# Rework of the semaphore protocol in the GNN kernel: slot credits in the three epilogues, per-slot load semaphores, the accumulator's clear and the index-copy wait

A Trainium2 kernel in raw Bass, reviewed for correctness before it was run.

## The reference

~~~python
import numpy as np
import jax
import jax.numpy as jnp
def _softmax(x, axis=-1):
    return jax.nn.softmax(x, axis=axis)
def _gelu(x):
    return jax.nn.gelu(x, approximate=True)
def _silu(x):
    return jax.nn.silu(x)
def _sigmoid(x):
    return jax.nn.sigmoid(x)
def _layernorm(x, axis=-1, eps=1e-05):
    m = jnp.mean(x, axis=axis, keepdims=True)
    v = jnp.var(x, axis=axis, keepdims=True)
    return (x - m) / jnp.sqrt(v + eps)
def _scatter_add(tgt, idx, src, axis=0):
    return tgt.at[idx].add(src)
def _segment_sum(src, seg, n):
    return jax.ops.segment_sum(src, seg, n)
kernel_name = 'mk_gnn_resnorm_d2_gnn_r8_460da1'
def setup_inputs(seed: int=0):
    np.random.seed(seed)
    _w = jnp.asarray
    def _rec_inputs():
        import jax
        import jax.numpy as jnp
        _gk = jax.random.key(seed)
        x = -0.000202 + 1 * jax.random.normal(jax.random.fold_in(_gk, 1), (12500, 64), jnp.float32)
        src = jax.random.randint(jax.random.fold_in(_gk, 2), (400000,), 0, 12500, jnp.int32)
        dst = jnp.minimum((12500 * jax.random.uniform(jax.random.fold_in(_gk, 3), (400000,)) ** 2.0).astype(jnp.int32), 99999)
        _o = jnp.argsort(dst, stable=True)
        src = src[_o]
        dst = dst[_o]
        edge_attr_3 = jax.random.uniform(jax.random.fold_in(_gk, 12), (400000, 3), jnp.float32, 0.0, 1)
        return (x, src, dst, edge_attr_3)
    x, src, dst, edge_attr_3 = _rec_inputs()
    def _L0_gnn_setup():
        import jax, jax.numpy as jnp
        import numpy as np
        N_NODES = 12500
        N_EDGES = 125000
        IN_DIM = 64
        OUT_DIM = 64
        ATTR_DIM = 3
        K = 3
        EPS = 1e-14
        def _gmm_conv(x, src, dst, edge_attr, g, mu, sigma, root_w, bias):
            E = edge_attr.shape[0]
            diff = edge_attr[:, None, :] - mu[None, :, :]
            gauss = jnp.exp(jnp.sum(-0.5 * diff * diff / (EPS + sigma[None] ** 2), axis=-1))
            xj = x[src] @ g
            msg = jnp.einsum('eko,ek->eo', xj.reshape(E, K, OUT_DIM), gauss)
            summed = jax.ops.segment_sum(msg, dst, num_segments=N_NODES)
            cnt = jax.ops.segment_sum(jnp.ones((E,), x.dtype), dst, num_segments=N_NODES)
            aggr = summed / jnp.maximum(cnt, 1.0)[:, None]
            return aggr + x @ root_w + bias
        key = jax.random.key(seed)
        ks = jax.random.split(key, 8)
        x = jax.random.normal(ks[0], (N_NODES, IN_DIM), dtype=jnp.float32)
        edge_index = jax.random.randint(ks[1], (2, N_EDGES), 0, N_NODES, dtype=jnp.int64)
        edge_attr = jax.random.uniform(ks[2], (N_EDGES, ATTR_DIM), dtype=jnp.float32)
        g = jax.random.normal(ks[3], (IN_DIM, K * OUT_DIM), dtype=jnp.float32) / np.sqrt(IN_DIM)
        mu = jax.random.normal(ks[4], (K, ATTR_DIM), dtype=jnp.float32) * 0.5
        sigma = jnp.ones((K, ATTR_DIM), dtype=jnp.float32)
        root_w = jax.random.normal(ks[5], (IN_DIM, OUT_DIM), dtype=jnp.float32) / np.sqrt(IN_DIM)
        bias = jnp.zeros((OUT_DIM,), dtype=jnp.float32)
        return {'x': x, 'edge_index': edge_index, 'edge_attr': edge_attr, 'g': g, 'mu': mu, 'sigma': sigma, 'root_w': root_w, 'bias': bias}
    _L0_gnn_all = _L0_gnn_setup()
    _L0_gnn_in = {k: v for k, v in _L0_gnn_all.items() if k in ('g', 'mu', 'sigma', 'root_w', 'bias')}
    del _L0_gnn_all
    def _L1_gnn_setup():
        import jax, jax.numpy as jnp
        import numpy as np
        N_NODES = 12500
        N_EDGES = 200000
        IN_F, HID_F, OUT_F = (64, 64, 64)
        def _sage_conv(h, W_self, W_neigh, b, edge_src, edge_dst, n_nodes):
            msg = h[edge_src]
            nbr_sum = jax.ops.segment_sum(msg, edge_dst, num_segments=n_nodes)
            deg = jax.ops.segment_sum(jnp.ones((edge_dst.shape[0],), h.dtype), edge_dst, num_segments=n_nodes)
            nbr_mean = nbr_sum / jnp.maximum(deg, 1.0)[:, None]
            return h @ W_self + nbr_mean @ W_neigh + b
        key = jax.random.key(seed)
        ks = jax.random.split(key, 9)
        s = 1.0 / np.sqrt(IN_F)
        return {'feats': jax.random.normal(ks[0], (N_NODES, IN_F), jnp.float32), 'W_self1': jax.random.normal(ks[1], (IN_F, HID_F), jnp.float32) * s, 'W_neigh1': jax.random.normal(ks[2], (IN_F, HID_F), jnp.float32) * s, 'b1': jax.random.normal(ks[3], (HID_F,), jnp.float32) * s, 'W_self2': jax.random.normal(ks[4], (HID_F, OUT_F), jnp.float32) * s, 'W_neigh2': jax.random.normal(ks[5], (HID_F, OUT_F), jnp.float32) * s, 'b2': jax.random.normal(ks[6], (OUT_F,), jnp.float32) * s, 'edge_src': jax.random.randint(ks[7], (N_EDGES,), 0, N_NODES, jnp.int64), 'edge_dst': jax.random.randint(ks[8], (N_EDGES,), 0, N_NODES, jnp.int64)}
    _L1_gnn_all = _L1_gnn_setup()
    _L1_gnn_in = {k: v for k, v in _L1_gnn_all.items() if k in ('W_self1', 'W_neigh1', 'b1', 'W_self2', 'W_neigh2', 'b2')}
    del _L1_gnn_all
    return {'x': x, 'src': src, 'dst': dst, 'edge_attr_3': edge_attr_3, 'L0_gnn_g': _L0_gnn_in['g'], 'L0_gnn_mu': _L0_gnn_in['mu'], 'L0_gnn_sigma': _L0_gnn_in['sigma'], 'L0_gnn_root_w': _L0_gnn_in['root_w'], 'L0_gnn_bias': _L0_gnn_in['bias'], 'L1_gnn_W_self1': _L1_gnn_in['W_self1'], 'L1_gnn_W_neigh1': _L1_gnn_in['W_neigh1'], 'L1_gnn_b1': _L1_gnn_in['b1'], 'L1_gnn_W_self2': _L1_gnn_in['W_self2'], 'L1_gnn_W_neigh2': _L1_gnn_in['W_neigh2'], 'L1_gnn_b2': _L1_gnn_in['b2']}
def reference(x, src, dst, edge_attr_3, L0_gnn_g, L0_gnn_mu, L0_gnn_sigma, L0_gnn_root_w, L0_gnn_bias, L1_gnn_W_self1, L1_gnn_W_neigh1, L1_gnn_b1, L1_gnn_W_self2, L1_gnn_W_neigh2, L1_gnn_b2):
    import jax
    import jax.numpy as jnp
    def _L0_gnn_ref(x, edge_index, edge_attr, g, mu, sigma, root_w, bias):
        import jax, jax.numpy as jnp
        import numpy as np
        N_NODES = 12500
        N_EDGES = 125000
        IN_DIM = 64
        OUT_DIM = 64
        ATTR_DIM = 3
        K = 3
        EPS = 1e-14
        def _gmm_conv(x, src, dst, edge_attr, g, mu, sigma, root_w, bias):
            E = edge_attr.shape[0]
            diff = edge_attr[:, None, :] - mu[None, :, :]
            gauss = jnp.exp(jnp.sum(-0.5 * diff * diff / (EPS + sigma[None] ** 2), axis=-1))
            xj = x[src] @ g
            msg = jnp.einsum('eko,ek->eo', xj.reshape(E, K, OUT_DIM), gauss)
            summed = jax.ops.segment_sum(msg, dst, num_segments=N_NODES)
            cnt = jax.ops.segment_sum(jnp.ones((E,), x.dtype), dst, num_segments=N_NODES)
            aggr = summed / jnp.maximum(cnt, 1.0)[:, None]
            return aggr + x @ root_w + bias
        src, dst = (edge_index[0], edge_index[1])
        h = x
        out = _gmm_conv(x, src, dst, edge_attr, g, mu, sigma, root_w, bias)
        return jax.nn.silu(out + h)
    def _L1_gnn_ref(feats, W_self1, W_neigh1, b1, W_self2, W_neigh2, b2, edge_src, edge_dst):
        import jax, jax.numpy as jnp
        import numpy as np
        N_NODES = 12500
        N_EDGES = 200000
        IN_F, HID_F, OUT_F = (64, 64, 64)
        def _sage_conv(h, W_self, W_neigh, b, edge_src, edge_dst, n_nodes):
            msg = h[edge_src]
            nbr_sum = jax.ops.segment_sum(msg, edge_dst, num_segments=n_nodes)
            deg = jax.ops.segment_sum(jnp.ones((edge_dst.shape[0],), h.dtype), edge_dst, num_segments=n_nodes)
            nbr_mean = nbr_sum / jnp.maximum(deg, 1.0)[:, None]
            return h @ W_self + nbr_mean @ W_neigh + b
        n = feats.shape[0]
        h = _sage_conv(feats, W_self1, W_neigh1, b1, edge_src, edge_dst, n)
        h = jax.nn.relu(h)
        return _sage_conv(h, W_self2, W_neigh2, b2, edge_src, edge_dst, n)
    edge_index = jnp.stack([src, dst])
    x = _layernorm(x + _L0_gnn_ref(x, edge_index, edge_attr_3, L0_gnn_g, L0_gnn_mu, L0_gnn_sigma, L0_gnn_root_w, L0_gnn_bias), axis=-1)
    x = _layernorm(x + _L1_gnn_ref(x, L1_gnn_W_self1, L1_gnn_W_neigh1, L1_gnn_b1, L1_gnn_W_self2, L1_gnn_W_neigh2, L1_gnn_b2, src, dst), axis=-1)
    return x
_drawn_inputs = setup_inputs
def setup_inputs(seed=0):
    import zlib
    import numpy as np
    out = dict(_drawn_inputs(seed))
    spreads = {'L0_gnn_sigma': (1.0, 0.2), 'L0_gnn_bias': (0.0, 0.1)}
    factors = {}
    for name, (base, spread) in spreads.items():
        noise = np.random.default_rng([zlib.crc32(name.encode()), seed]).standard_normal(out[name].shape)
        drawn = base * np.exp(spread * noise) if base else spread * noise
        out[name] = jnp.asarray(drawn.astype(out[name].dtype))
    for name, factor in factors.items():
        out[name] = (out[name] * factor).astype(out[name].dtype)
    return out
~~~

## The kernel before

This version passed the check below.

~~~python
from contextlib import ExitStack
import concourse.bass as bass
from concourse import mybir
F32 = mybir.dt.float32
I32 = mybir.dt.int32
ALU = mybir.AluOpType
ACT = mybir.ActivationFunctionType
AX_X = mybir.AxisListType.X
P = 128
D = 64
K = 3
A = 3
TN = 125
LN_EPS = 1e-5
SIGMA_EPS = 1e-14
def gnn_kernel(nc, x, src, dst, attr, g, mu, sigma, root_w, bias, w_self1, w_neigh1, b1,
               w_self2, w_neigh2, b2, out):
    N = x.shape[0]
    E = src.shape[0]
    NT = N // TN
    NB = E // P
    CH = 125
    BC = NB // CH
    SB = 5
    NS = BC // SB
    GT = 4
    NG = NT // GT
    assert NT * TN == N and NB * P == E and CH * BC == NB and NS * SB == BC and NG * GT == NT
    AW = K * D + 1
    table1 = nc.dram_tensor("table_x1", [N, D], F32).ap()
    table2 = nc.dram_tensor("table_h", [N, D], F32).ap()
    with ExitStack() as ctx:
        def sb(name, shape, dt=F32):
            return ctx.enter_context(nc.sbuf_tensor(name, shape, dt))
        def ps(name, shape):
            return ctx.enter_context(nc.psum_tensor(name, shape, F32))
        def sem(name):
            return ctx.enter_context(nc.semaphore(name))
        src_col = sb("src_col", [P, NB], I32)
        dst_col = sb("dst_col", [P, NB])
        w_col = sb("w_col", [P, K, NB])
        acc = sb("acc", [P, NT, AW])
        gath = sb("gath", [P, 2, BC, D])
        wgath = sb("wgath", [P, BC, AW])
        onehot = sb("onehot", [P, NS, SB, P])
        idx = sb("idx", [P, 2, BC], I32)
        local = sb("local", [P, BC])
        acc_flat = acc[:].rearrange("p t a -> p (t a)")
        attr_nat = acc_flat[0:CH, 0:A * BC * P].rearrange("p (e a) -> p e a", a=A)
        w_nat = acc_flat[0:CH, A * BC * P:2 * A * BC * P].rearrange("p (k e) -> p k e", k=K)
        dst_nat = wgath[:].rearrange("p b a -> p (b a)")[0:CH, 0:BC * P]
        src_nat = gath[:].rearrange("p s b d -> p (s b d)")[0:CH, 0:BC * P]
        sq_nat = onehot[:].rearrange("p n b c -> p (n b c)")[0:CH, 0:BC * P]
        assert 2 * A * BC * P <= NT * AW and BC * P <= BC * AW
        musig = sb("musig", [P, 2, K * A])
        consts = sb("consts", [P, 4, K * A])
        iota = sb("iota", [P, P])
        pidx = sb("pidx", [P, 1])
        ident = sb("ident", [P, P])
        later = sb("later", [P, P])
        tile_base = sb("tile_base", [P, NT])
        span = sb("span", [P, 2])
        spi = sb("spi", [P, 2], I32)
        sq_t = sb("sq_t", [P, 2])
        fix = sb("fix", [P, 2])
        win = sb("win", [P, 2])
        win_tab = sb("win_tab", [1, 3, P], I32)
        cat = sb("cat", [P, 2, GT, 2 * P])
        catT = sb("catT", [P, 2, 2, GT, TN])
        bias_t = sb("bias_t", [P, 3, D])
        w0 = sb("w0", [P, 2, D])
        w1 = sb("w1", [P, D])
        w2 = sb("w2", [P, D])
        rcount = sb("rcount", [P, NT])
        stat = sb("stat", [P, 4, NT])
        eps_t = sb("eps_t", [P, 1])
        sums = ps("sums", [P, 512])
        ptr = [[ps(f"ptr{s}{h}", [P, 512]) for h in range(2)] for s in range(2)]
        pout = [ps(f"pout{s}", [P, 512]) for s in range(2)]
        s_load = sem("s_load")
        s_src = sem("s_src")
        s_attr = sem("s_attr")
        s_const = sem("s_const")
        s_pre = sem("s_pre")
        s_sq = sem("s_sq")
        s_wexp = sem("s_wexp")
        s_nat = [sem(f"s_nat{f}") for f in range(5)]
        s_tr = sem("s_tr")
        s_evv = sem("s_evv")
        s_eva = sem("s_eva")
        s_wt = sem("s_wt")
        s_wp = sem("s_wp")
        s_tab = sem("s_tab")
        s_v = sem("s_v")
        s_table = sem("s_table")
        passes = []
        for p in range(3):
            passes.append({k: sem(f"s{p}_{k}") for k in (
                "idx", "gath0", "gath1", "gfree", "wg", "local", "oh", "ohused", "added", "zero", "done")})
        epis = []
        for p in range(3):
            epis.append({k: sem(f"e{p}_{k}") for k in (
                "x", "cata", "catv", "tr", "eva", "evv", "mm", "z", "keep", "fin", "finv", "fina", "seq")})
        s_out = sem("s_out")
        s_tick = sem("s_tick")
        block = ctx.enter_context(nc.Block())
        FIELDS = 5
        EV = [(k, min(4, BC - k)) for k in range(0, BC, 4)]
        evs = [(f, k, m) for f in range(FIELDS) for k, m in EV]
        nats = [src_nat, dst_nat] + [w_nat[:, k, :] for k in range(K)]
        cols = [src_col[:], dst_col[:]] + [w_col[:, k, :] for k in range(K)]
        banks = [ptr[0][0], ptr[0][1], ptr[1][0], ptr[1][1]]
        def pairs(eng, n, body):
            with eng.Fori(0, n // 2, 1) as i:
                body(i * 2, 0, i)
                body(i * 2 + 1, 1, i)
            if n % 2:
                body(n - 1, 0, n // 2)
        tables = [x, table1, table2]
        def evacuate(eng, n, f, k, m, done):
            eng.wait_ge(s_tr, n + 1)
            o = cols[f].rearrange("p (q k) -> p k q", k=BC)[:, k:k + m, :]
            i = banks[n % 4][:, 0:m * CH].rearrange("p (k q) -> p k q", k=m)
            (eng.copy if eng is nc.scalar else eng.tensor_copy)(o, i).then_inc(done, 1)
        def epilogue_act(act, n):
            e = epis[n]
            last = 2 * D if n == 0 else 0
            def group(c, s, i):
                if n:
                    own = 0 if n == 1 else 2 * D
                    act.wait_ge(passes[n]["done"], 1)
                    act.wait_ge(e["tr"], c)
                    act.copy(cat[0:TN, s, :, 0:D],
                             acc[0:TN, bass.ds(c * GT, GT), own:own + D]).then_inc(e["cata"], 1)
                act.wait_ge(e["tr"], c + 1 + 1)
                act.copy(catT[:, s, 0], ptr[s][0][:, 0:GT * TN].rearrange("p (t q) -> p t q", t=GT)).then_inc(e["eva"], 1)
                if n == 0:
                    act.wait_ge(e["catv"], c + 1)
                    act.copy(acc[0:TN, bass.ds(c * GT, GT), D:2 * D],
                             cat[0:TN, s, :, 3 * D:4 * D]).then_inc(e["keep"], 1)
            pairs(act, NG, group)
            f = acc[0:TN, :, :]
            if n == 0:
                act.wait_ge(e["finv"], 1)
                act.activation(f[:, :, 2 * D:3 * D], f[:, :, 0:D], ACT.Silu).then_inc(e["fina"], 1)
            if n != 1:
                act.wait_ge(e["finv"], 2)
                act.activation(f[:, :, D:2 * D], f[:, :, 0:D], ACT.Square).then_inc(e["fina"], 1)
                act.wait_ge(e["finv"], 3)
                act.activation(stat[0:TN, 2, :], stat[0:TN, 1, :], ACT.Sqrt, bias=eps_t[0:TN, :],
                               scale=1.0 / D).then_inc(e["fina"], 1)
        def epilogue_dve(dve, n, link):
            e, m = epis[n], passes[n]
            if n == 0:
                link(nc.vector.tensor_scalar(rcount[0:TN, :], acc[0:TN, :, K * D], 1.0, None, ALU.max))
                link(nc.vector.reciprocal(rcount[0:TN, :], rcount[0:TN, :]))
            for _ in range(1):
                dve.sem_inc(e["tr"], 1)
            dve.sem_inc(e["z"], 1)
            dve.sem_inc(e["keep"], 1)
            def group(c, s, i):
                rc = rcount[0:TN, bass.ds(c * GT, GT)]
                dve.wait_ge(e["tr"], c)
                if n == 0:
                    nc.vector.tensor_tensor(cat[0:TN, s, :, 0:K * D], acc[0:TN, bass.ds(c * GT, GT), 0:K * D],
                                            rc[:, :, None].broadcast_to([TN, GT, K * D]), ALU.mult).then_inc(e["catv"], 1)
                    dve.wait_ge(e["tr"], c + 1 + 1)
                    nc.vector.tensor_copy(catT[:, s, 1], ptr[s][1][:, 0:GT * TN].rearrange("p (t q) -> p t q", t=GT)).then_inc(e["evv"], 1)
                else:
                    nc.vector.tensor_tensor(cat[0:TN, s, :, D:2 * D], acc[0:TN, bass.ds(c * GT, GT), D:2 * D],
                                            rc[:, :, None].broadcast_to([TN, GT, D]), ALU.mult).then_inc(e["catv"], 1)
                dve.wait_ge(e["mm"], c + 1)
                slot = (0, 2 * D, D)[n]
                o = acc[0:TN, bass.ds(c * GT, GT), slot:slot + D]
                nc.vector.tensor_tensor(o, pout[s][0:TN, 0:GT * D].rearrange("p (t d) -> p t d", t=GT),
                                        bias_t[0:TN, n, None, :].broadcast_to([TN, GT, D]), ALU.add).then_inc(e["z"], 1)
            pairs(dve, NG, group)
            f = acc[0:TN, :, :]
            a, b, c = (f[:, :, j * D:(j + 1) * D] for j in range(3))
            dve.wait_ge(e["z"], NG + 1)
            if n == 1:
                nc.vector.tensor_scalar(c, c, 0.0, None, ALU.max).then_inc(e["fin"], 1)
                dve.wait_ge(e["fin"], 1)
                return
            if n == 0:
                dve.wait_ge(e["keep"], NG + 1)
                nc.vector.tensor_tensor(a, a, b, ALU.add).then_inc(e["finv"], 1)
                dve.wait_ge(e["fina"], 1)
                link(nc.vector.tensor_tensor(a, b, c, ALU.add))
            else:
                link(nc.vector.tensor_tensor(a, a, b, ALU.add))
                dve.sem_inc(e["finv"], 1)
            link(nc.vector.tensor_reduce(stat[0:TN, 0, :], a, AX_X, ALU.add))
            link(nc.vector.tensor_scalar(stat[0:TN, 0, :], stat[0:TN, 0, :], 1.0 / D, None, ALU.mult))
            nc.vector.tensor_tensor(a, a, stat[0:TN, 0, :, None].broadcast_to([TN, NT, D]), ALU.subtract).then_inc(e["finv"], 1)
            dve.wait_ge(e["fina"], 2 if n == 0 else 1)
            dve.wait_ge(e["finv"], 2)
            nc.vector.tensor_reduce(stat[0:TN, 1, :], b, AX_X, ALU.add).then_inc(e["finv"], 1)
            dve.wait_ge(e["fina"], 3 if n == 0 else 2)
            link(nc.vector.reciprocal(stat[0:TN, 3, :], stat[0:TN, 2, :]))
            nc.vector.tensor_tensor(a, a, stat[0:TN, 3, :, None].broadcast_to([TN, NT, D]), ALU.mult).then_inc(e["fin"], 1)
        @block.sync
        def _(sp):
            nat = lambda a: a.rearrange("(q e) -> q e", q=CH)
            sp.dma_start(dst_nat.bitcast(I32), nat(dst)).then_inc(s_load, 16)
            sp.dma_start(attr_nat.rearrange("p e a -> p (e a)"),
                         attr.rearrange("(q e) a -> q (e a)", q=CH)).then_inc(s_attr, 16)
            sp.dma_start(src_nat.bitcast(I32), nat(src)).then_inc(s_src, 16)
            for h in range(2):
                sp.dma_start(w0[h * D:(h + 1) * D, 0, :], g[:, h * D:(h + 1) * D]).then_inc(s_wt, 16)
            sp.dma_start(w0[0:D, 1, :], g[:, 2 * D:3 * D]).then_inc(s_wt, 16)
            sp.dma_start(w0[D:P, 1, :], root_w).then_inc(s_wt, 16)
            for t, a, b in ((w1, w_self1, w_neigh1), (w2, w_self2, w_neigh2)):
                sp.dma_start(t[0:D, :], a).then_inc(s_wt, 16)
                sp.dma_start(t[D:P, :], b).then_inc(s_wt, 16)
            xg = x.rearrange("(t p) d -> p t d", p=TN)
            e = epis[0]
            def load_x(c, s, i):
                sp.wait_ge(e["x"], c * 16)
                sp.wait_ge(e["tr"], c)
                sp.wait_ge(e["keep"], c)
                sp.dma_start(cat[0:TN, s, :, 3 * D:4 * D],
                             xg[:, bass.ds(c * GT, GT), :]).then_inc(e["x"], 16)
            pairs(sp, NG, load_x)
            sp.wait_ge(epis[0]["fin"], 1)
            sp.dma_start(table1.rearrange("(t p) d -> p t d", p=TN), acc[0:TN, :, 0:D]).then_inc(s_table, 16)
            sp.wait_ge(epis[1]["fin"], 1)
            sp.dma_start(table2.rearrange("(t p) d -> p t d", p=TN), acc[0:TN, :, 2 * D:3 * D]).then_inc(s_table, 16)
            sp.wait_ge(epis[2]["fin"], 1)
            sp.dma_start(out.rearrange("(t p) d -> p t d", p=TN), acc[0:TN, :, 0:D]).then_inc(s_out, 16)
            sp.wait_ge(s_out, 16)
        @block.gpsimd
        def _(pool):
            nc.gpsimd.iota(iota[:], pattern=[[1, P]], base=0, channel_multiplier=0,
                           allow_small_or_imprecise_dtypes=True).then_inc(s_const, 1)
            nc.gpsimd.iota(pidx[:], pattern=[[1, 1]], base=0, channel_multiplier=1,
                           allow_small_or_imprecise_dtypes=True).then_inc(s_const, 1)
            nc.gpsimd.iota(tile_base[:], pattern=[[TN, NT]], base=0, channel_multiplier=0,
                           allow_small_or_imprecise_dtypes=True).then_inc(s_const, 1)
            pool.wait_ge(s_const, 3)
            for n, m in enumerate(passes):
                if n:
                    pool.wait_ge(s_table, 16 * n)
                def gather(c, s, i):
                    pool.wait_ge(m["idx"], c + 1)
                    pool.sem_inc(s_tick, 1)
                    pool.wait_ge(m["gfree"], c + 1)
                    pool.sem_inc(s_tick, 1)
                    for b in range(BC):
                        pool.indirect_dma_start(
                            out=gath[:, s, b, :], out_offset=None, in_=tables[n],
                            in_offset=bass.IndirectOffsetOnAxis(ap=idx[:, s, b:b + 1], axis=0),
                        ).then_inc(m[f"gath{s}"], 16)
                pairs(pool, CH, gather)
        @block.scalar
        def _(act):
            act.dma_start(musig[:, 0, :], mu.rearrange("k a -> (k a)").partition_broadcast(P)).then_inc(s_pre, 16)
            act.dma_start(musig[:, 1, :], sigma.rearrange("k a -> (k a)").partition_broadcast(P)).then_inc(s_pre, 16)
            for j, b in enumerate((bias, b1, b2)):
                act.dma_start(bias_t[:, j, :], b.partition_broadcast(P)).then_inc(s_wt, 16)
            act.wait_ge(s_attr, 16)
            act.wait_ge(s_v, 1)
            for j in range(K * A):
                if j:
                    act.wait_ge(s_sq, 2 * j)
                act.activation(sq_nat, attr_nat[:, :, j % A], ACT.Square,
                               bias=consts[0:CH, 0, j:j + 1]).then_inc(s_sq, 1)
            act.wait_ge(s_sq, 2 * K * A)
            for k in range(K):
                act.activation(w_nat[:, k, :], w_nat[:, k, :], ACT.Exp).then_inc(s_nat[2 + k], 1)
            for n, (f, k, m) in enumerate(evs):
                if n % 2:
                    evacuate(act, n, f, k, m, s_eva)
            act.wait_ge(s_evv, (len(evs) + 1) // 2)
            act.wait_ge(s_eva, len(evs) // 2)
            for n, m in enumerate(passes):
                def copy_idx(c, s, i):
                    act.wait_ge(m[f"gath{s}"], 16 * BC * i)
                    act.copy(idx[:, s, :], src_col[:, bass.ds(c * BC, BC)]).then_inc(m["idx"], 1)
                pairs(act, CH, copy_idx)
                epilogue_act(act, n)
        @block.tensor
        def _(pe):
            pe.wait_ge(s_v, 4)
            for n, (f, k, m) in enumerate(evs):
                if k == 0:
                    pe.wait_ge(s_nat[f], 1)
                if n >= 4:
                    pe.wait_ge(s_eva if n % 2 else s_evv, (n - 4) // 2 + 1)
                for j in range(m):
                    t = pe.transpose(banks[n % 4][:, j * CH:(j + 1) * CH],
                                     nats[f][:, (k + j) * P:(k + j + 1) * P], ident[0:CH, 0:CH])
                t.then_inc(s_tr, 1)
            pe.wait_ge(s_wp, 1)
            for j, (c, r) in enumerate(((0, ident), (1, ident), (1, later))):
                t = pe.matmul(sums[0:1, j * P:j * P + CH], win[0:CH, c:c + 1], r[0:CH, 0:CH], start=True, stop=True)
            t.then_inc(s_wp, 1)
            pe.wait_ge(s_tab, 1)
            for n, m in enumerate(passes):
                width = AW if n == 0 else D
                def chunk(c, s, i):
                    many = pe.value_load(win_tab[0:1, 1, bass.ds(c, 1)], min_val=1, max_val=NT)
                    before = pe.value_load(win_tab[0:1, 2, bass.ds(c, 1)], min_val=0, max_val=NT * CH)
                    with pe.Fori(0, many, 1) as w:
                        k = before + w
                        if n:
                            pe.wait_ge(m[f"gath{s}"], 16 * BC * (i + 1))
                        pe.wait_ge(m["added"], k)
                        for t in range(NS):
                            if n == 0:
                                pe.wait_ge(m["wg"], c * NS + t + 1)
                            pe.wait_ge(m["oh"], k * NS + t + 1)
                            for b in range(SB):
                                moving = wgath[:, t * SB + b, :] if n == 0 else gath[:, s, t * SB + b, :]
                                mm = pe.matmul(sums[0:TN, 0:width], onehot[:, t, b, 0:TN], moving,
                                               start=(t == 0 and b == 0), stop=(t == NS - 1 and b == SB - 1))
                            mm.then_inc(m["ohused"], 1)
                pairs(pe, CH, chunk)
                e = epis[n]
                pe.wait_ge(s_wt, 16 * 11)
                weights = [[w0[:, 0, :], w0[:, 1, :]], [w1[:]], [w2[:]]][n]
                def group(c, s, i):
                    if n:
                        pe.wait_ge(e["cata"], c + 1)
                    else:
                        pe.wait_ge(e["x"], (c + 1) * 16)
                    pe.wait_ge(e["catv"], c + 1)
                    for h in range(len(weights)):
                        for t in range(GT):
                            mm = pe.transpose(ptr[s][h][:, t * TN:(t + 1) * TN],
                                              cat[0:TN, s, t, h * P:(h + 1) * P], ident[0:TN, 0:TN])
                    mm.then_inc(e["tr"], 1)
                    pe.wait_ge(e["eva"], c + 1)
                    if n == 0:
                        pe.wait_ge(e["evv"], c + 1)
                    pe.wait_ge(e["z"], c)
                    for t in range(GT):
                        for h in range(len(weights)):
                            mm = pe.matmul(pout[s][0:TN, t * D:(t + 1) * D], catT[:, s, h, t, :], weights[h],
                                           start=(h == 0), stop=(h == len(weights) - 1))
                    mm.then_inc(e["mm"], 1)
                pairs(pe, NG, group)
        @block.vector
        def _(dve):
            chain = [0]
            def link(ins):
                chain[0] += 1
                ins.then_inc(s_v, 1)
                dve.wait_ge(s_v, chain[0])
            def bc(ap, dims):
                return ap.broadcast_to(dims)
            dve.wait_ge(s_pre, 32)
            link(nc.vector.tensor_scalar(consts[:, 0, :], musig[:, 0, :], -1.0, None, ALU.mult))
            link(nc.vector.tensor_tensor(consts[:, 1, :], musig[:, 1, :], musig[:, 1, :], ALU.mult))
            dve.wait_ge(s_const, 3)
            nc.vector.tensor_scalar(consts[:, 2, :], consts[:, 1, :], SIGMA_EPS, -2.0, ALU.add, ALU.mult)
            nc.vector.memset(eps_t[:], LN_EPS)
            link(nc.vector.tensor_scalar(ident[:], iota[:], pidx[:, 0:1], None, ALU.is_equal))
            nc.vector.reciprocal(consts[:, 3, :], consts[:, 2, :])
            link(nc.vector.tensor_scalar(later[:], iota[:], pidx[:, 0:1], None, ALU.is_gt))
            dve.wait_ge(s_load, 16)
            nc.vector.tensor_copy(dst_nat, dst_nat.bitcast(I32)).then_inc(s_nat[1], 1)
            dve.wait_ge(s_src, 16)
            nc.vector.tensor_copy(src_nat, src_nat.bitcast(I32)).then_inc(s_nat[0], 1)
            for j in range(K * A):
                k, a = divmod(j, A)
                dve.wait_ge(s_sq, 2 * j + 1)
                if a == 0:
                    nc.vector.tensor_scalar(w_nat[:, k, :], sq_nat, consts[0:CH, 3, j:j + 1], None,
                                            ALU.mult).then_inc(s_sq, 1)
                else:
                    nc.vector.scalar_tensor_tensor(w_nat[:, k, :], sq_nat, consts[0:CH, 3, j:j + 1],
                                                   w_nat[:, k, :], ALU.mult, ALU.add).then_inc(s_sq, 1)
            dve.wait_ge(s_nat[1], 1)
            nc.vector.tensor_reduce(span[0:CH, 0:1], dst_nat, AX_X, ALU.min)
            link(nc.vector.tensor_reduce(span[0:CH, 1:2], dst_nat, AX_X, ALU.max))
            link(nc.vector.tensor_scalar(sq_t[0:CH], span[0:CH], 1.0 / TN, None, ALU.mult))
            link(nc.vector.tensor_copy(spi[0:CH], sq_t[0:CH]))
            link(nc.vector.tensor_copy(sq_t[0:CH], spi[0:CH]))
            for _ in range(1):
                link(nc.vector.scalar_tensor_tensor(fix[0:CH], sq_t[0:CH], float(TN), span[0:CH], ALU.mult, ALU.is_gt))
                link(nc.vector.tensor_tensor(sq_t[0:CH], sq_t[0:CH], fix[0:CH], ALU.subtract))
                link(nc.vector.tensor_scalar(fix[0:CH], sq_t[0:CH], float(TN), float(TN), ALU.mult, ALU.add))
                link(nc.vector.tensor_tensor(fix[0:CH], fix[0:CH], span[0:CH], ALU.is_le))
                link(nc.vector.tensor_tensor(sq_t[0:CH], sq_t[0:CH], fix[0:CH], ALU.add))
            link(nc.vector.tensor_copy(win[0:CH, 0:1], sq_t[0:CH, 0:1]))
            link(nc.vector.tensor_tensor(win[0:CH, 1:2], sq_t[0:CH, 1:2], sq_t[0:CH, 0:1], ALU.subtract))
            nc.vector.tensor_scalar(win[0:CH, 1:2], win[0:CH, 1:2], 1.0, None, ALU.add).then_inc(s_wp, 1)
            for n, (f, k, m) in enumerate(evs):
                if n % 2 == 0:
                    evacuate(dve, n, f, k, m, s_evv)
            dve.wait_ge(s_wp, 2)
            nc.vector.tensor_copy(win_tab[0:1, :, 0:CH], sums[0:1, 0:3 * P].rearrange("o (j c) -> o j c", j=3)[:, :, 0:CH]).then_inc(s_tab, 1)
            dve.wait_ge(s_tab, 1)
            dve.wait_ge(s_evv, (len(evs) + 1) // 2)
            dve.wait_ge(s_eva, len(evs) // 2)
            for n, m in enumerate(passes):
                lo, width = (0, AW) if n == 0 else (D, D)
                if n == 0:
                    nc.vector.memset(wgath[:, :, K * D:AW], 1.0)
                for _ in range(2):
                    dve.sem_inc(m["gfree"], 1)
                nc.vector.memset(acc[0:TN, :, lo:lo + width], 0.0).then_inc(m["zero"], 1)
                dve.wait_ge(m["zero"], 1)
                def chunk(c, s, i):
                    first = dve.value_load(win_tab[0:1, 0, bass.ds(c, 1)], min_val=0, max_val=NT - 1)
                    many = dve.value_load(win_tab[0:1, 1, bass.ds(c, 1)], min_val=1, max_val=NT)
                    before = dve.value_load(win_tab[0:1, 2, bass.ds(c, 1)], min_val=0, max_val=NT * CH)
                    if n == 0:
                        dve.wait_ge(m[f"gath{s}"], 16 * BC * (i + 1))
                        for t in range(NS):
                            sl = slice(t * SB, (t + 1) * SB)
                            w = w_col[:, :, bass.ds(c * BC + t * SB, SB)].rearrange("p k b -> p b k")
                            wg = nc.vector.tensor_tensor(
                                wgath[:, sl, 0:K * D].rearrange("p b (k d) -> p b k d", k=K),
                                gath[:, s, sl, :][:, :, None, :].broadcast_to([P, SB, K, D]),
                                w[:, :, :, None].broadcast_to([P, SB, K, D]), ALU.mult)
                            wg.then_inc(m["wg"], 1)
                        dve.wait_ge(m["wg"], NS * (c + 1))
                        dve.sem_inc(m["gfree"], 1)
                    with dve.Fori(0, many, 1) as w:
                        k = before + w
                        tile = nc.s_assert_within(first + w, 0, NT - 1,
                                                  skip_runtime_bounds_check_because="first + many <= NT")
                        nc.vector.tensor_scalar(local[:], dst_col[:, bass.ds(c * BC, BC)],
                                                tile_base[:, bass.ds(tile, 1)], None,
                                                ALU.subtract).then_inc(m["local"], 1)
                        dve.wait_ge(m["local"], k + 1)
                        for t in range(NS):
                            nc.vector.tensor_tensor(
                                onehot[:, t, :, 0:TN],
                                iota[:, None, 0:TN].broadcast_to([P, SB, TN]),
                                local[:, t * SB:(t + 1) * SB, None].broadcast_to([P, SB, TN]),
                                ALU.is_equal).then_inc(m["oh"], 1)
                        dve.wait_ge(m["ohused"], NS * (k + 1))
                        a = acc[0:TN, bass.ds(tile, 1), lo:lo + width].rearrange("p t d -> p (t d)")
                        nc.vector.tensor_tensor(a, sums[0:TN, 0:width], a, ALU.add).then_inc(m["added"], 1)
                    if n:
                        dve.wait_ge(m["added"], before + many)
                        dve.sem_inc(m["gfree"], 1)
                pairs(dve, CH, chunk)
                total = dve.value_load(win_tab[0:1, 2, CH - 1:CH], min_val=0, max_val=NT * CH) + \
                    dve.value_load(win_tab[0:1, 1, CH - 1:CH], min_val=1, max_val=NT)
                dve.wait_ge(m["added"], total)
                dve.sem_inc(m["done"], 1)
                epilogue_dve(dve, n, link)
_INS = ["x", "src", "dst", "edge_attr_3", "L0_gnn_g", "L0_gnn_mu", "L0_gnn_sigma", "L0_gnn_root_w", "L0_gnn_bias",
        "L1_gnn_W_self1", "L1_gnn_W_neigh1", "L1_gnn_b1", "L1_gnn_W_self2", "L1_gnn_W_neigh2", "L1_gnn_b2"]
def kernel(**inputs):
    import numpy as np
    import concourse.bacc as bacc
    from concourse.bass_utils import run_bass_kernel_spmd
    nc = bacc.Bacc("TRN2", target_bir_lowering=False, num_devices=1)
    arrays, args = {}, []
    for name in _INS:
        a = np.ascontiguousarray(inputs[name])
        arrays[f"in_{name}"] = a
        args.append(nc.dram_tensor(f"in_{name}", a.shape, mybir.dt.from_np(a.dtype), kind="ExternalInput").ap())
    shape = arrays["in_x"].shape
    args.append(nc.dram_tensor("out", shape, F32, kind="ExternalOutput").ap())
    gnn_kernel(nc, *args)
    r = run_bass_kernel_spmd(nc, [arrays], core_ids=[0])
    return r.results[0]["out"]
~~~

## The change

The change makes the double-buffer bookkeeping uniform. The epilogue semaphores `tr`, `z` and `keep` start with two credits, one per slot, and every wait on them counts from there. Loads of `x` in the first epilogue get one semaphore per slot, so two loads can be in flight. The clear of `acc` becomes the first increment of `added`, which replaces the separate `zero` semaphore, and the index copy waits on the same `gfree` credit as the gathers.

~~~diff
--- before.py
+++ after.py
@@ -95,13 +95,13 @@
         s_table = sem("s_table")
         passes = []
         for p in range(3):
             passes.append({k: sem(f"s{p}_{k}") for k in (
-                "idx", "gath0", "gath1", "gfree", "wg", "local", "oh", "ohused", "added", "zero", "done")})
+                "idx", "gath0", "gath1", "gfree", "wg", "local", "oh", "ohused", "added", "done")})
         epis = []
         for p in range(3):
             epis.append({k: sem(f"e{p}_{k}") for k in (
-                "x", "cata", "catv", "tr", "eva", "evv", "mm", "z", "keep", "fin", "finv", "fina", "seq")})
+                "x0", "x1", "cata", "catv", "tr", "eva", "evv", "mm", "z", "keep", "fin", "finv", "fina", "seq")})
         s_out = sem("s_out")
         s_tick = sem("s_tick")
         block = ctx.enter_context(nc.Block())
         FIELDS = 5
@@ -128,12 +128,12 @@
             def group(c, s, i):
                 if n:
                     own = 0 if n == 1 else 2 * D
                     act.wait_ge(passes[n]["done"], 1)
-                    act.wait_ge(e["tr"], c)
+                    act.wait_ge(e["tr"], c + 1)
                     act.copy(cat[0:TN, s, :, 0:D],
                              acc[0:TN, bass.ds(c * GT, GT), own:own + D]).then_inc(e["cata"], 1)
-                act.wait_ge(e["tr"], c + 1 + 1)
+                act.wait_ge(e["tr"], c + 3)
                 act.copy(catT[:, s, 0], ptr[s][0][:, 0:GT * TN].rearrange("p (t q) -> p t q", t=GT)).then_inc(e["eva"], 1)
                 if n == 0:
                     act.wait_ge(e["catv"], c + 1)
                     act.copy(acc[0:TN, bass.ds(c * GT, GT), D:2 * D],
@@ -153,19 +153,17 @@
             e, m = epis[n], passes[n]
             if n == 0:
                 link(nc.vector.tensor_scalar(rcount[0:TN, :], acc[0:TN, :, K * D], 1.0, None, ALU.max))
                 link(nc.vector.reciprocal(rcount[0:TN, :], rcount[0:TN, :]))
-            for _ in range(1):
-                dve.sem_inc(e["tr"], 1)
-            dve.sem_inc(e["z"], 1)
-            dve.sem_inc(e["keep"], 1)
+            for free in ("tr", "z", "keep"):
+                dve.sem_inc(e[free], 2)
             def group(c, s, i):
                 rc = rcount[0:TN, bass.ds(c * GT, GT)]
-                dve.wait_ge(e["tr"], c)
+                dve.wait_ge(e["tr"], c + 1)
                 if n == 0:
                     nc.vector.tensor_tensor(cat[0:TN, s, :, 0:K * D], acc[0:TN, bass.ds(c * GT, GT), 0:K * D],
                                             rc[:, :, None].broadcast_to([TN, GT, K * D]), ALU.mult).then_inc(e["catv"], 1)
-                    dve.wait_ge(e["tr"], c + 1 + 1)
+                    dve.wait_ge(e["tr"], c + 3)
                     nc.vector.tensor_copy(catT[:, s, 1], ptr[s][1][:, 0:GT * TN].rearrange("p (t q) -> p t q", t=GT)).then_inc(e["evv"], 1)
                 else:
                     nc.vector.tensor_tensor(cat[0:TN, s, :, D:2 * D], acc[0:TN, bass.ds(c * GT, GT), D:2 * D],
                                             rc[:, :, None].broadcast_to([TN, GT, D]), ALU.mult).then_inc(e["catv"], 1)
@@ -176,15 +174,15 @@
                                         bias_t[0:TN, n, None, :].broadcast_to([TN, GT, D]), ALU.add).then_inc(e["z"], 1)
             pairs(dve, NG, group)
             f = acc[0:TN, :, :]
             a, b, c = (f[:, :, j * D:(j + 1) * D] for j in range(3))
-            dve.wait_ge(e["z"], NG + 1)
+            dve.wait_ge(e["z"], NG + 2)
             if n == 1:
                 nc.vector.tensor_scalar(c, c, 0.0, None, ALU.max).then_inc(e["fin"], 1)
                 dve.wait_ge(e["fin"], 1)
                 return
             if n == 0:
-                dve.wait_ge(e["keep"], NG + 1)
+                dve.wait_ge(e["keep"], NG + 2)
                 nc.vector.tensor_tensor(a, a, b, ALU.add).then_inc(e["finv"], 1)
                 dve.wait_ge(e["fina"], 1)
                 link(nc.vector.tensor_tensor(a, b, c, ALU.add))
             else:
@@ -215,13 +213,12 @@
                 sp.dma_start(t[D:P, :], b).then_inc(s_wt, 16)
             xg = x.rearrange("(t p) d -> p t d", p=TN)
             e = epis[0]
             def load_x(c, s, i):
-                sp.wait_ge(e["x"], c * 16)
-                sp.wait_ge(e["tr"], c)
-                sp.wait_ge(e["keep"], c)
+                sp.wait_ge(e["tr"], c + 1)
+                sp.wait_ge(e["keep"], c + 1)
                 sp.dma_start(cat[0:TN, s, :, 3 * D:4 * D],
-                             xg[:, bass.ds(c * GT, GT), :]).then_inc(e["x"], 16)
+                             xg[:, bass.ds(c * GT, GT), :]).then_inc(e[f"x{s}"], 16)
             pairs(sp, NG, load_x)
             sp.wait_ge(epis[0]["fin"], 1)
             sp.dma_start(table1.rearrange("(t p) d -> p t d", p=TN), acc[0:TN, :, 0:D]).then_inc(s_table, 16)
             sp.wait_ge(epis[1]["fin"], 1)
@@ -274,9 +271,9 @@
             act.wait_ge(s_evv, (len(evs) + 1) // 2)
             act.wait_ge(s_eva, len(evs) // 2)
             for n, m in enumerate(passes):
                 def copy_idx(c, s, i):
-                    act.wait_ge(m[f"gath{s}"], 16 * BC * i)
+                    act.wait_ge(m["gfree"], c + 1)
                     act.copy(idx[:, s, :], src_col[:, bass.ds(c * BC, BC)]).then_inc(m["idx"], 1)
                 pairs(act, CH, copy_idx)
                 epilogue_act(act, n)
         @block.tensor
@@ -304,9 +301,9 @@
                     with pe.Fori(0, many, 1) as w:
                         k = before + w
                         if n:
                             pe.wait_ge(m[f"gath{s}"], 16 * BC * (i + 1))
-                        pe.wait_ge(m["added"], k)
+                        pe.wait_ge(m["added"], k + 1)
                         for t in range(NS):
                             if n == 0:
                                 pe.wait_ge(m["wg"], c * NS + t + 1)
                             pe.wait_ge(m["oh"], k * NS + t + 1)
@@ -322,9 +319,9 @@
                 def group(c, s, i):
                     if n:
                         pe.wait_ge(e["cata"], c + 1)
                     else:
-                        pe.wait_ge(e["x"], (c + 1) * 16)
+                        pe.wait_ge(e[f"x{s}"], 16 * (i + 1))
                     pe.wait_ge(e["catv"], c + 1)
                     for h in range(len(weights)):
                         for t in range(GT):
                             mm = pe.transpose(ptr[s][h][:, t * TN:(t + 1) * TN],
@@ -332,9 +329,9 @@
                     mm.then_inc(e["tr"], 1)
                     pe.wait_ge(e["eva"], c + 1)
                     if n == 0:
                         pe.wait_ge(e["evv"], c + 1)
-                    pe.wait_ge(e["z"], c)
+                    pe.wait_ge(e["z"], c + 1)
                     for t in range(GT):
                         for h in range(len(weights)):
                             mm = pe.matmul(pout[s][0:TN, t * D:(t + 1) * D], catT[:, s, h, t, :], weights[h],
                                            start=(h == 0), stop=(h == len(weights) - 1))
@@ -399,10 +396,9 @@
                 if n == 0:
                     nc.vector.memset(wgath[:, :, K * D:AW], 1.0)
                 for _ in range(2):
                     dve.sem_inc(m["gfree"], 1)
-                nc.vector.memset(acc[0:TN, :, lo:lo + width], 0.0).then_inc(m["zero"], 1)
-                dve.wait_ge(m["zero"], 1)
+                nc.vector.memset(acc[0:TN, :, lo:lo + width], 0.0).then_inc(m["added"], 1)
                 def chunk(c, s, i):
                     first = dve.value_load(win_tab[0:1, 0, bass.ds(c, 1)], min_val=0, max_val=NT - 1)
                     many = dve.value_load(win_tab[0:1, 1, bass.ds(c, 1)], min_val=1, max_val=NT)
                     before = dve.value_load(win_tab[0:1, 2, bass.ds(c, 1)], min_val=0, max_val=NT * CH)
@@ -432,17 +428,18 @@
                                 iota[:, None, 0:TN].broadcast_to([P, SB, TN]),
                                 local[:, t * SB:(t + 1) * SB, None].broadcast_to([P, SB, TN]),
                                 ALU.is_equal).then_inc(m["oh"], 1)
                         dve.wait_ge(m["ohused"], NS * (k + 1))
+                        dve.wait_ge(m["added"], k + 1)
                         a = acc[0:TN, bass.ds(tile, 1), lo:lo + width].rearrange("p t d -> p (t d)")
                         nc.vector.tensor_tensor(a, sums[0:TN, 0:width], a, ALU.add).then_inc(m["added"], 1)
                     if n:
-                        dve.wait_ge(m["added"], before + many)
+                        dve.wait_ge(m["added"], before + many + 1)
                         dve.sem_inc(m["gfree"], 1)
                 pairs(dve, CH, chunk)
                 total = dve.value_load(win_tab[0:1, 2, CH - 1:CH], min_val=0, max_val=NT * CH) + \
                     dve.value_load(win_tab[0:1, 1, CH - 1:CH], min_val=1, max_val=NT)
-                dve.wait_ge(m["added"], total)
+                dve.wait_ge(m["added"], total + 1)
                 dve.sem_inc(m["done"], 1)
                 epilogue_dve(dve, n, link)
 _INS = ["x", "src", "dst", "edge_attr_3", "L0_gnn_g", "L0_gnn_mu", "L0_gnn_sigma", "L0_gnn_root_w", "L0_gnn_bias",
         "L1_gnn_W_self1", "L1_gnn_W_neigh1", "L1_gnn_b1", "L1_gnn_W_self2", "L1_gnn_W_neigh2", "L1_gnn_b2"]
~~~

## The check

The check is the build for the chip, then a run in the instruction-level simulator with its race detector on. The run must end, and the outputs must be finite and agree with the reference within bounds. The ways it can end:

A. it passes
B. a data race: two accesses to the same memory (SBUF, PSUM or DRAM) that nothing orders, a PSUM bank conflict among them
C. a semaphore race: a wait that different increments can meet, or an increment or clear that is not ordered with a wait and can change what the wait sees
D. deadlock or hang: instructions wait on each other for ever, whether the build finds the cycle, the simulator stops, or the run times out
E. NaN or inf turns up in an output or on the way
F. wrong values: finite, but they differ from the reference by more than the check allows
G. a read of memory that was never written or still holds another tile's data, or an access out of bounds
H. the build refuses the kernel: no space, an operand or instruction that the hardware rules do not allow, or a check of the builder such as low-precision accumulation
I. the chip stops the program with an error

## The review, before the run

Sizes used below: NT=100, NB=3125, CH=125, BC=25, NS=5, NG=25. `pairs` runs 62 (CH) or 12 (NG) double trips plus one tail trip in slot 0.

**`tr`.** DVE adds 2, then PE adds 1 per group.
- The slot-free wait `c + 1` means c-1 groups are transposed, so group c-2 has left the slot. For c=0 and c=1 the credit alone meets it.
- The transposed wait `c + 3` is 2 + (c+1). All copies moved: ACT twice, DVE twice, SP once.
- PE increments only after `catv >= c + 1`, which DVE raises after the credit. No PE increment can stand in for the credit.

**`z`.** PE waits `c + 1`, so DVE has read group c-2 from `pout[s]`. The final count is 2+25, matching `NG + 2`.

**`keep`.** SP waits `c + 1`, so ACT has copied group c-2 out of `cat`. The final wait is `NG + 2`. ACT's first increment follows `tr >= 3`, hence follows the credit.

**`x0`/`x1`.** Slot 0 takes 13 loads, with a last wait of 16*13; slot 1 takes 12. The next load of a slot needs group c-2's transposes, and those waited for that slot's previous load. Two loads therefore never share a semaphore in flight, and dropping `wait_ge(e["x"], c * 16)` is safe. Load 0 now waits for the epilogue's credit. Weight loads precede it on SP, so nothing is held in a cycle.

**`added`.** The memset gives 1 and each window gives 1.
- PE's `k + 1` means the clear and windows 0..k-1 are done, which protects `sums`.
- DVE's new `wait_ge(m["added"], k + 1)` precedes window k's own increment and needs only earlier ones. There is no self-wait.
- The chunk end uses `before + many + 1` and the pass end `total + 1`; both moved by one.

**Removal of the `zero` wait.** The clear of `acc` is still ordered before the first read-modify-write by the DVE wait. The ones column of `wgath` is set before that memset on the same in-order engine. PE waits for `added >= 1` and for `wg` before reading it. The `wg` products write columns 0:192 and the memset writes column 192, so they are disjoint. The earlier version already ran interleaved column accesses concurrently in `cat` (DMA against DVE), so disjoint columns of an SBUF buffer such as these are not reported.

**`idx` reuse.** ACT overwrites slot s after `gfree >= c + 1`, so chunk c-2 is released.
- In pass 0 that release follows DVE's wait on the full `gath{s}` count.
- In passes 1 and 2 it follows PE's gather wait, then `ohused`, then `added`. `many` is at least 1, so the chain exists for every chunk.
- Either way the gathers that read `idx` have landed.
- Across passes the new credit comes after the old pass and its epilogue.

**Cycles.** ACT needs `gfree` for chunk c-2, which needs gathers from earlier index copies and the work of PE and DVE on chunks up to c-2. DVE gives the two starting credits before any chunk. PE and DVE alternate on `added` and `ohused` as before.

**Other buffers.**
- `catT` and `ptr` keep their order: PE transposes group c after matmul c-2 and after `eva`/`evv`.
- PSUM is unchanged at seven banks.
- `local` and `onehot` are still guarded by `local`, `oh` and `ohused`.
- The pass 1 and 2 clears touch columns D:2D, while the table stores read 0:D or 2D:3D.
- No reference to `x` or `zero` remains, and the semaphore count stays equal: one fewer per pass, one more per epilogue.

**Numerics, shapes, initialisation.** Unchanged; no operand of an arithmetic instruction moved.

**Least trust.** `dve.sem_inc(e[free], 2)` is the only increment by 2; the rest of the file uses 1, or 16 for DMAs. The Trainium skill's overview gives 1 as the rule for compute semaphores. This is a sequencer add that takes an explicit amount, and a wait at 1 is met by a jump to 2, so a refusal looks unlikely. Next is the removed barrier after the memsets, closed above.

A 86%, B 4%, C 4%, D 2%, E 0.5%, F 1%, G 0.5%, H 1.5%, I 0.5%

Forecast: A.

## The result

The version passed the check.

## Which parts matter

Each of these was run through the same check:

- the change without its part at lines 132 to 167 (from `act.wait_ge(e["tr"], c)`) of the kernel before: deadlocked ("DeadlockException: Deadlock detected! / simulate(): machine quiescent with 9 timeline(s) still parked — deadlock: /   core 0 I-1007: parked on SemWait { wait: SyncWait { sync_type: semaphore, id: 161, ant_name: Some("e0_finv"), wait_mode: sem_ge_imm, wait_value: Some(1), wait_reg: None }, receive_overhead_ns: 8 }")

## Why

**Epilogue credits.** `dve.sem_inc(e[free], 2)` sets `tr`, `z` and `keep` to 2, and each of the 25 groups adds 1 to `tr` and `z`, and in the first epilogue to `keep`. A slot-free wait of `c + 1` is met once c-1 groups are through, so group c-2 has left the slot. The transposed-data wait `c + 3` needs c+1 transposed groups, so it includes group c. The final waits `NG + 2` equal 2 + 25.

The run with lines 132 to 167 put back shows what follows when these numbers disagree. There the credit is 1, while SP still waits on `tr` and `keep` for `c + 1`, PE waits on `z` for `c + 1`, and DVE ends on `NG + 2`. The groups still get through one at a time: after c groups each count is 1 + c, which just meets `c + 1`. After the last group `z` stands at 26, and `dve.wait_ge(e["z"], NG + 2)` asks for 27. No increment of `z` remains.

The printed wait fits this. It names `e0_finv` at value 1, and in code order that is ACT's `act.wait_ge(e["finv"], 1)`, placed after `pairs(act, NG, group)`. ACT has therefore finished its groups. The first increment of `finv` is DVE's, on the sum of `a` and `b`, which stands after DVE's waits on `z` and `keep`. So ACT waits for DVE, and by the count DVE waits for a credit that was never given. The message prints one of nine parked timelines and not DVE's, so DVE's place is counted from the code. `keep` would also be short, at 26 against 27, but `z` comes first.

A slip the other way, two credits with the old `c + 1 + 1`, would let a copy out of `ptr` start before group c was transposed. Not run.

**Loads of `x`.** Two loads may now be in flight, and each slot has its own semaphore. PE waits `16 * (i + 1)` on it. The next load into the slot waits for `tr >= c + 1`, so for the transposes of group c-2, which themselves waited for that slot's earlier load. On one shared semaphore, increments of load c+1 could have helped meet the wait for load c. Not run.

**`added`.** The memset gives 1 and each window gives 1. PE's `k + 1` means that the clear and windows 0 to k-1 have landed, so `sums` may be overwritten. DVE's new wait of `k + 1` stands before the add of window k and orders the clear before the first read of `acc`. `before + many + 1` and `total + 1` carry the same shift. In pass 0, leaving `total` unshifted would let the epilogue start before the last add was known to have landed; in passes 1 and 2 the last chunk's `before + many + 1` already covers it. Not run.

**`idx`.** ACT waits `gfree >= c + 1`, two credits plus releases of chunks 0 to c-2. In pass 0 DVE releases a chunk after the full `gath{s}` count. In passes 1 and 2 the release follows `added`, behind `ohused`, behind PE's own wait on `gath{s}`. In both cases the gathers that read that slot of `idx` are done.

**Not settled.** Only the credit amounts and the `tr` waits of ACT and DVE were taken out. The per-slot loads, the merged clear and the `gfree` wait rest on the pass of the whole and on the counts above. Whether the two credits save time is not shown.

## On a chip

No run on a chip is shown. The pass shows that the build and the simulator accept a step of 2 in `sem_inc`, while the skill's overview gives 1 for compute semaphores, and nothing here shows that step on hardware. From the code, the credits guard no data by themselves: those for `tr`, `z` and `keep` come after waits on finished work, and the opening `gfree` credits release no reader of `wgath` or `acc`.

## The review in hindsight

The forecast of A was right. The deciding step was to count each credited semaphore from its first increment to its last wait and to confirm that every user had moved: "All copies moved: ACT twice, DVE twice, SP once", and "The final count is 2+25, matching `NG + 2`". The run with the old credit lines put back deadlocked, and by the count it is this sum that failed there, since one missing credit leaves the final wait unmeetable.

The place named as deserving least trust, `dve.sem_inc(e[free], 2)`, was doubted for the form of the instruction. The build took it. The line is a sensitive one, but through the agreement of its value with waits on four engines.

One step rests on evidence outside the change. The remark that such disjoint columns are not reported was inferred from how the earlier version used `cat`. The case it covers is the ones column of `wgath` beside the products: both are DVE writes that no longer have a wait between them, and their columns are disjoint. PE's reads of both are ordered by `added` and `wg`. The pass agrees with the remark.

## What to carry to other kernels

When the starting credit of a semaphore changes, list every wait on it across all engines, the final drain wait included, and recompute each as credit plus finished trips. A partial change can run every trip and hang only at the drain, as by the count the run with one credit and `NG + 2` did. The parked wait in a deadlock message may be a victim, so follow the code back from it to the engine that should have raised it. When more DMAs may be in flight, give each slot its own semaphore: the Trainium skill's "DMA: Bandwidth & Descriptors" reports that two transfers sharing one can meet a wait before the earlier has landed.
